# A change to a kernel

A Trainium2 kernel in raw Bass. Each change is traced through the code before it is run; then its result is given, and at the end why.

## The kernel

This version passes the check below. Parts that the changes do not touch are left out, as marked.

~~~python
from contextlib import ExitStack
import concourse.bass as bass
from concourse import mybir
F32 = mybir.dt.float32
I32 = mybir.dt.int32
ALU = mybir.AluOpType
ACT = mybir.ActivationFunctionType
AX = mybir.AxisListType
P = 128
EPS = 1e-5
class Step:
    def __init__(self, count, n, base=0, unroll=1, turn=None):
        self.count, self.n, self.base, self.unroll, self.turn = count, n, base, unroll, turn
    def number(self, k=0):
        return self.n + k if self.turn is None else self.turn * self.unroll + (self.base + self.n + k)
    def least(self, k=0):
        return self.base + self.n + k
    def there(self, k=0):
        return self.turn is not None or 0 <= self.n + k < self.count
    def of(self, size, k=0):
        use, place = divmod(self.n + k, size)
        if self.turn is None:
            return use, place
        return self.turn * (self.unroll // size) + (self.base // size + use), place
    def do(self, stage, k=0, ring=2):
        if self.there(k):
            stage(*self.of(2, k), *(self.of(ring, k) if ring != 2 else ()))
def run(eng, count, loops, behind, body):
    done = 0
    for begin, end, unroll in loops:
        assert begin % unroll == 0 and end % unroll == 0
        for n in range(done, begin):
            body(Step(count, n))
        with eng.Fori(0, (end - begin) // unroll) as turn:
            turn = eng.snap(turn)
            for n in range(unroll):
                body(Step(count, n, begin, unroll, turn))
        done = end
    for n in range(done, count + behind):
        body(Step(count, n))
def gnn_layer(nc, x, src, dst, edge_attr, W1_f, b1_f, W2_f, b2_f, W1_r, b1_r, W2_r, b2_r, Wn1, bn1, Wn2, bn2, out):
    N, D = x.shape
    E = src.shape[0]
    M = W2_f.shape[1]
    assert D == 64 and M == P
    SRC, DST = 0, 1
    JT = 2
    KB = 2 * JT
    NT = -(-E // (P * JT)) * JT
    NB = NT // JT
    PAIRS = NB // 2
    TB = NT // 2
    TAIL = E - (NT - 1) * P
    RING = 4
    LOOK = 3
    EARLY = 4
    assert NB % 2 == 0 and 0 < TAIL < P and TB < P
    SPARE = N
    PAD = SPARE + KB * P
    ROWS = -(-(PAD + 2 * P) // P) * P
    ZC = (ROWS - N) * M // P
    G = 8
    WIN = G * P
    NW = -(-N // WIN)
    NRING = 4
    LASTP = (N - (NW - 1) * WIN) // G
    KEPT = NW // NRING
    MORE = 18
    MORE_FROM = KEPT - MORE
    assert NW % 2 == 0 and N % G == 0 and G * D == 2 * KB * D and 2 * KEPT <= PAIRS and 4 * KEPT <= NB
    table = nc.dram_tensor("table", (ROWS, M), F32, kind="Internal").ap()
    numbers = nc.dram_tensor("numbers", (2, NT * P), I32, kind="Internal").ap()
    behind_nodes = table[N:ROWS, :].rearrange("r m -> (r m)").rearrange("(p c) -> p c", p=P)
    with ExitStack() as ctx:
        def sb(name, shape, dt=F32):
            return ctx.enter_context(nc.sbuf_tensor(name, shape, dt))
        def sem(name):
            return ctx.enter_context(nc.semaphore(name))
        def sems(name):
            return [sem(f"{name}{s}") for s in range(2)]
        bank = [ctx.enter_context(nc.psum_tensor(f"bank{b}", [P, 512], F32)) for b in range(8)]
        ident = sb("ident", [P, P])
# ... lines 83 to 102 left out
        def two(name, shape, dt=F32):
            return [sb(f"{name}{s}", [P] + shape, dt) for s in range(2)]
# ... lines 105 to 125 left out
        before = two("before", [KB])
# ... lines 127 to 129 left out
        to_send = two("to_send", [KB, M])
        nx = [sb(f"nx{p}", [P, G, D]) for p in range(NRING)]
        ntab = [same[p // 2][:, :, :].rearrange("p a b -> p (a b)")[:, p % 2 * G * M:(p % 2 + 1) * G * M]
                for p in range(NRING)]
        all_sums = sb("all_sums", [P, NW, G])
        all_rstd = sb("all_rstd", [P, NW, G])
        ncentred = two("ncentred", [G, D])
        nsquares = two("nsquares", [G, D])
        nvar = two("nvar", [G])
        nstd = two("nstd", [G])
        nh = [sb(f"nh{p}", [P, G, D]) for p in range(NRING)]
        nxh = [nh[2], nh[3], nsquares[0]]
        idle = to_send[0][:, 0:2, :].rearrange("p k m -> p (k m)")
        kept_more = sb("kept_more", [P, MORE, G * D])
        zeros = kept_more[:, 0:2, :].rearrange("p a c -> p (a c)")[:, 0:ZC]
        nturned = two("nturned", [G // 2 * P])
        nhidden = two("nhidden", [G * P])
        nout = ncentred
        s_params = sem("params_in")
        s_wn1h = sem("wn1_h_in")
        s_padded = sem("pad_numbers_written")
        s_ends = sem("ends_in")
        s_numbers = sem("numbers_stored")
        s_zeros = sem("zeros_made")
        s_table0 = sem("behind_nodes_zeroed")
        s_filled = sem("constants_filled")
        s_const = sem("constants_ready")
        s_eps = sem("eps_ready")
        s_rowf = sem("ends_as_float")
        s_b2wide = sem("b2_widened")
        s_setup_pe = sem("setup_products")
        s_setup_ev = sem("setup_copied")
        s_edge_in = sems("edge_in_")
        s_others = sems("others_in_")
        s_gat = [sem(f"gather_at_ready{p}") for p in range(RING)]
        s_got = [sem(f"rows_gathered{p}") for p in range(RING)]
        s_got_even = sems("even_rows_gathered_")
        s_first = sem("gather_first_ready")
        s_paused = sem("pause_done")
        s_sums = sems("sums_ready")
# ... lines 170 to 184 left out
        s_tospare = sems("to_spare_ready")
        s_moved = sems("moved_ready")
        s_sat = sems("scatter_at_ready")
        s_joined = sems("joined")
        s_send = sems("to_send_ready")
        s_added = sems("rows_added")
        s_gathers_begun = sem("gathers_begun")
        s_scatters_begun = sem("scatters_begun")
        s_loads_held = sem("loads_held")
        b_x = [sem(f"b_x_in{p}") for p in range(NRING)]
        b_sums = sems("b_sums_ready")
        b_centred = sems("b_centred_ready")
        b_squared = sems("b_squares_ready")
        b_var = sems("b_var_ready")
        b_std = sems("b_std_ready")
        b_rstd = sems("b_rstd_ready")
        b_h = sems("b_h_ready")
        b_turn = sems("b_transposed")
        b_turned = sems("b_turned_ready")
        b_product = sems("b_product_done")
        b_rows = sems("b_rows_ready")
        b_stored = sems("b_rows_stored")
        e_means = sem("e_scaled_means_ready")
        e_x = [sem(f"e_x_in{p}") for p in range(NRING)]
        e_h = sems("e_h_ready")
        e_xh = sems("e_x_plus_h")
        e_stored = [sem(f"e_x_plus_h_stored{p}") for p in range(NRING - 1)]
        n_x = [sem(f"n_x_plus_h_in{p}") for p in range(NRING - 1)]
        n_tab = [sem(f"n_table_in{p}") for p in range(NRING)]
        n_turned = sems("n_table_transposed")
        n_hidden = sems("n_hidden_ready")
# ... lines 216 to 220 left out
        N_PARAMS = 16
        block = ctx.enter_context(nc.Block())
        def first(i):
            return isinstance(i, int) and i == 0
        def in_ring(w, k):
            place = w.of(NRING, k)[1]
            return not (place == NRING - 1 or place == 1 and MORE_FROM <= w.least(k) // NRING < KEPT)
        def skipped(w, k):
            return MORE if w.of(NRING, k)[1] == 1 and w.least(k) // NRING >= KEPT else 0
        def kept_slot(w, k):
            turn, place = w.of(NRING, k)
            if place == 1:
                return kept_more[:, bass.ds(turn - MORE_FROM, 1), :].rearrange("p a (g d) -> p (a g) d", d=D)
            return got_even[:, bass.ds(2 * turn, 2), :].rearrange("p a (g d) -> p (a g) d", d=D)
        def load_ends(eng, end, a):
            full, rest = TB * P, (TB - 1) // 16 * 16
            eng.wait_ge(s_padded, 2)
            eng.dma_start(ends_int[:, end, 0, :], a[0:full].rearrange("(t p) -> t p", p=P)).then_inc(s_ends, 16)
            eng.dma_start(ends_int[0:rest, end, 1, :],
                          a[full:full + rest * P].rearrange("(t p) -> t p", p=P)).then_inc(s_ends, 16)
            eng.dma_start(ends_int[rest:TB - 1, end, 1, :],
                          a[full + rest * P:E - TAIL].rearrange("(t p) -> t p", p=P)).then_inc(s_ends, 16)
            eng.dma_start(ends_int[TB - 1:TB, end, 1, 0:TAIL],
                          a[E - TAIL:E].rearrange("(t p) -> t p", t=1)).then_inc(s_ends, 16)
        @block.sync
        def _(sp):
            def param(to, of):
                sp.dma_start(to, of).then_inc(s_params, 16)
            def set_up():
                Step(NW, 0).do(load_x_begin, 0, ring=NRING)
                load_ends(sp, SRC, src)
                for half in range(2):
                    sp.dma_start(wn1_h[half * D:(half + 1) * D, half, :], Wn1[M:M + D, :]).then_inc(s_wn1h, 16)
                for k in range(1, 6):
                    Step(NW, 0).do(load_x_begin, k, ring=NRING)
                param(w1_ends[:, 1, :], W1_f[0:2 * D, :])
                param(w1_ends[0:D, 0, :], W1_r[D:2 * D, :])
                param(w1_ends[D:2 * D, 0, :], W1_r[0:D, :])
                param(w1_edge[:, 0, :], W1_r[2 * D:3 * D, :])
                param(w1_edge[:, 1, :], W1_f[2 * D:3 * D, :])
                param(wn2[:, :], Wn2)
                param(b1[:, 0:1], b1_r.rearrange("(p a) -> p a", a=1))
                param(b1[:, 1:2], b1_f.rearrange("(p a) -> p a", a=1))
                param(bn1_col[:, :], bn1.rearrange("(p a) -> p a", a=1))
                for half in range(2):
                    param(bn2_col[half * D:(half + 1) * D, :], bn2.rearrange("(p a) -> p a", a=1))
                sp.wait_ge(s_ends, 8 * 16)
                for end in (SRC, DST):
                    sp.dma_start(numbers[end, :].rearrange("(b t p) -> t b p", b=2, p=P),
                                 ends_int[:, end, :, :]).then_inc(s_numbers, 16)
            def load(i, s):
                last = isinstance(i, int) and i == PAIRS - 1 and s == 1
                first_edge = (2 * i + s) * (JT * P)
                if not first(i):
                    sp.wait_ge(s_turn[s], i)
                    sp.wait_ge(s_same[s], i)
                if last:
                    sp.dma_start(edge_in[s][:, 0, :],
                                 edge_attr[first_edge:first_edge + P, :]).then_inc(s_edge_in[s], 16)
                    sp.dma_start(edge_in[s][0:TAIL, 1, :], edge_attr[first_edge + P:E, :]).then_inc(s_edge_in[s], 16)
                else:
                    sp.dma_start(edge_in[s][:, :, :], edge_attr[bass.ds(first_edge, JT * P), :]
                                 .rearrange("(j p) d -> p j d", p=P)).then_inc(s_edge_in[s], 16)
                for end in (SRC, DST):
                    sp.dma_start(others[s][:, :, end, :],
                                 numbers[end:end + 1, bass.ds(first_edge, JT * P)]
                                 .rearrange("a (j p) -> a j p", p=P).to_broadcast([P, JT, P])
                                 ).then_inc(s_others[s], 16)
            def node_rows(a, i, s):
                return a[bass.ds((2 * i + s) * WIN, WIN), :].rearrange("(p g) d -> p (g d)", g=G)
            def is_last(i, s):
                return isinstance(i, int) and 2 * i + s == NW - 1
            def last_rows(a):
                return a[(NW - 1) * WIN:N, :].rearrange("(p g) d -> p (g d)", g=G)
            def load_window(a, i, s, to, landed):
                if is_last(i, s):
                    sp.dma_start(to[0:LASTP, :], last_rows(a)).then_inc(landed, 16)
                else:
                    sp.dma_start(to, node_rows(a, i, s)).then_inc(landed, 16)
            def store_window(a, i, s, of, stored):
                if is_last(i, s):
                    sp.dma_start(last_rows(a), of[0:LASTP, :]).then_inc(stored, 16)
                else:
                    sp.dma_start(node_rows(a, i, s), of).then_inc(stored, 16)
            def flat(a):
                return a[:, :, :].rearrange("p g d -> p (g d)")
            def load_x_begin(i, s, turn, place):
                if not first(turn):
                    sp.wait_ge(b_centred[s], i - 1)
                load_window(x, i, s, flat(nx[place]), b_x[place])
            def load_x_edge(i, s, turn, place):
                if not first(turn):
                    sp.wait_ge(e_xh[s], i - 1)
                else:
                    sp.wait_ge(b_centred[s], NW // 2)
                load_window(x, i, s, flat(nx[place]), e_x[place])
            def store_rows(i, s):
                sp.wait_ge(b_rows[s], 2 * (i + 1))
                store_window(table[0:N, :], i, s, nhidden[s][:, :], b_stored[s])
            def begin(w):
                w.do(load_x_begin, 6, ring=NRING)
                if w.least() == NW - 1:
                    for k in range(2):
                        Step(NW, 0).do(load_x_edge, k, ring=NRING)
                w.do(store_rows, -1)
                if w.least() == 3:
                    sp.wait_ge(s_numbers, 32)
                    load(0, 0)
                    load(0, 1)
                    sp.wait_ge(s_zeros, 1)
                    sp.dma_start(behind_nodes, zeros).then_inc(s_table0, 16)
            set_up()
            run(sp, NW, [(4, 88, 4)], 1, begin)
            def store_xh(w, k):
                if not w.there(k) or not in_ring(w, k):
                    return
                i, s = w.of(2, k)
                sp.wait_ge(e_xh[s], i + 1)
                place = w.of(NRING, k)[1]
                store_window(out, i, s, flat(nxh[place]), e_stored[place])
            def behind_scatter(i, s):
                if not first(i) and not (isinstance(i, int) and i == 1):
                    sp.wait_ge(s_added[s], 16 * KB * (i - 1))
                    sp.sem_inc(s_loads_held, 1)
            def batch(w):
                w.do(behind_scatter)
                if w.least() >= 2:
                    w.do(load)
                w.do(load_x_edge, 2, ring=NRING)
                store_xh(w, -1)
            run(sp, NB, [(4, MORE_FROM * NRING, 4), (MORE_FROM * NRING, 92, 4)], 1, batch)
            def load_xh(w, k):
                if not w.there(k) or not in_ring(w, k):
                    return
                i, s = w.of(2, k)
                turn, place = w.of(NRING, k)
                if not first(turn):
                    sp.wait_ge(n_out[s], i - 1)
                load_window(out, i, s, flat(nx[place]), n_x[place])
            def load_table(i, s, turn, place):
                if not first(turn):
                    sp.wait_ge(n_turned[s], 2 * (i - 1))
                load_window(table[0:N, :], i, s, ntab[place], n_tab[place])
            def store(i, s):
                sp.wait_ge(n_out[s], i + 1)
                store_window(out, i, s, flat(nout[s]), n_stored[s])
# ... lines 367 to 372 left out
            for s in range(2):
                sp.wait_ge(s_added[s], 16 * KB * PAIRS)
            for k in range(3):
                Step(NW, 0).do(load_table, k, ring=NRING)
            def window(w):
                w.do(load_table, 3, ring=NRING)
                w.do(store, -2)
                if w.least() >= 2:
                    load_xh(w, 2)
# ... lines 382 to 386 left out
        def _(pool):
            for end in (SRC, DST):
                pool.iota(ends_int[:, end, :, :], pattern=[[0, 2], [1, P]], base=PAD + end * P,
                          channel_multiplier=0).then_inc(s_padded, 1)
            pool.iota(spare[:, :], pattern=[[P, KB]], base=SPARE, channel_multiplier=1,
                      allow_small_or_imprecise_dtypes=True).then_inc(s_const, 1)
            pool.memset(ident[:, :], 0.0).then_inc(s_filled, 1)
            pool.memset(from_here[:, :], 1.0).then_inc(s_filled, 1)
            pool.wait_ge(s_filled, 2)
            pool.affine_select(out=ident[:, :], in_=ident[:, :], compare_op=ALU.not_equal, fill=1.0, base=0,
                               pattern=[[-1, P]], channel_multiplier=1).then_inc(s_const, 1)
            pool.affine_select(out=from_here[:, :], in_=from_here[:, :], compare_op=ALU.is_ge, fill=0.0, base=0,
                               pattern=[[1, P]], channel_multiplier=-1).then_inc(s_const, 1)
            def gather(to, numbers, landed, tiles=range(KB)):
                for k in tiles:
                    pool.indirect_dma_start(to[:, k * D:(k + 1) * D], None, x,
                                            bass.IndirectOffsetOnAxis(ap=numbers[:, k:k + 1], axis=0)
                                            ).then_inc(landed, 16)
            def scatter(i, s):
                pool.wait_ge(s_sat[s], i + 1)
                pool.wait_ge(s_send[s], i + 1)
                if s == 1:
                    pool.wait_ge(s_added[0], 16 * KB * (i + 1))
                elif not first(i):
                    pool.wait_ge(s_added[1], 16 * KB * i)
                else:
                    pool.wait_ge(s_table0, 16)
                    for q in range(2):
                        pool.wait_ge(b_stored[q], 16 * (NW // 2))
                pool.sem_inc(s_scatters_begun, 1)
                for k in range(KB):
                    pool.indirect_dma_start(table, bass.IndirectOffsetOnAxis(ap=scatter_at[s][:, k:k + 1], axis=0),
                                            to_send[s][:, k, :], None, compute_op=ALU.add).then_inc(s_added[s], 16)
            def gather_odd(w):
                pair = w.of(2, 2 * LOOK)[0]
                turn, place = w.of(2 * RING, 2 * LOOK)
                place //= 2
                half = w.n % 2
                if isinstance(pair, int) and pair < RING:
                    numbers = gather_first[:, (2 * pair + 1) * KB:(2 * pair + 2) * KB]
                else:
                    numbers = gather_at[place]
                    if half == 0:
                        pool.wait_ge(s_gat[place], turn)
                        pool.wait_ge(s_centred[1], pair - RING + 1)
                        pool.sem_inc(s_gathers_begun, 1)
                gather(got_odd[place][:, 0, :], numbers, s_got[place], range(half * JT, (half + 1) * JT))
            pool.wait_ge(s_first, 1)
            pauses = 0
            for b in range(NB):
                i, s = divmod(b, 2)
                at = gather_first[:, b * KB:(b + 1) * KB]
                for k in range(KB):
# ... lines 440 to 445 left out
                    if pauses:
                        pool.wait_ge(s_paused, pauses)
                    pool.memset(idle, 0.0).then_inc(s_paused, 1)
                    pauses += 1
            def batch(w):
                w.do(scatter)
                if w.there(2 * LOOK):
                    gather_odd(w)
            run(pool, NB, [(8, 88, 2 * RING)], 0, batch)
        @block.scalar
        def _(act):
            def param(to, of):
                act.dma_start(to, of).then_inc(s_params, 16)
            def more_params():
                param(w2[:, 0, :], W2_r)
                param(w2[:, 1, :], W2_f)
                param(wn1_agg[:, :], Wn1[0:M, :])
                param(b2[:, 0:1], b2_r.rearrange("(p a) -> p a", a=1))
                param(b2[:, 1:2], b2_f.rearrange("(p a) -> p a", a=1))
# ... lines 465 to 467 left out
            def square(i, s):
                act.wait_ge(s_centred[s], i + 1)
                if not first(i):
                    act.wait_ge(s_var[s], i)
                act.activation(squares[s][:, :, :], centred[s][:, :, :], ACT.Square,
                               scale=D ** -0.5).then_inc(s_squared[s], 1)
            def root(i, s):
                act.wait_ge(s_var[s], i + 1)
                act.activation(std[s][:, :], var[s][:, :], ACT.Sqrt, bias=eps[:, 0:1]).then_inc(s_std[s], 1)
            def copy_turned(i, s):
                act.wait_ge(s_turn[s], i + 1)
                if not first(i):
                    act.wait_ge(s_l1[s], i)
                act.copy(turned[s][:, :], bank[s][:, 0:JT * P]).then_inc(s_turned[s], 1)
                act.copy(turned_edge[s][:, :], bank[s][0:D, JT * P:2 * JT * P]).then_inc(s_turned[s], 1)
            def relu(i, s):
                act.wait_ge(s_l1[s], i + 1)
                if not first(i):
                    act.wait_ge(s_l2[s], i)
                for end in (SRC, DST):
                    act.activation(hidden[s][:, end, :], bank[2 + s][:, end * JT * P:(end + 1) * JT * P], ACT.Relu,
                                   bias=b1[:, end:end + 1]).then_inc(s_hidden[s], 1)
            def copy_sums(i, s):
                act.wait_ge(s_joined[s], i + 1)
                if not first(i):
                    act.wait_ge(s_added[s], 16 * KB * i)
                elif s == 0:
                    act.wait_ge(s_paused, KB * (PAIRS + LOOK))
                act.copy(to_send[s][:, :, :].rearrange("p k m -> p (k m)"), bank[6 + s][:, :]).then_inc(s_send[s], 1)
            def h_window(w, groups):
                if not w.there():
# ... lines 499 to 512 left out
            def batch(w):
# ... lines 514 to 523 left out
                if w.least() == 0:
                    act.wait_ge(e_means, 1)
                h_window(w, range(G) if fill else range(G // 2, G))
            def square_begin(i, s):
                act.wait_ge(b_centred[s], i + 1)
                if not first(i):
                    act.wait_ge(b_var[s], i)
                act.activation(nsquares[s][:, :, :], ncentred[s][:, :, :], ACT.Square,
                               scale=D ** -0.5).then_inc(b_squared[s], 1)
            def root_begin(i, s):
                act.wait_ge(b_var[s], i + 1)
                act.activation(nstd[s][:, :], nvar[s][:, :], ACT.Sqrt, bias=eps[:, 0:1]).then_inc(b_std[s], 1)
            def copy_begin(i, s):
                act.wait_ge(b_turn[s], i + 1)
                if not first(i):
                    act.wait_ge(b_product[s], i)
                act.copy(nturned[s][:, :], bank[s][:, :]).then_inc(b_turned[s], 1)
            def copy_rows(half):
                def copy(i, s):
                    act.wait_ge(b_product[s], i + 1)
                    if not first(i):
                        act.wait_ge(b_stored[s], 16 * i)
                    act.copy(nhidden[s][:, half * 512:(half + 1) * 512], bank[2 + 2 * s + half][:, :]
                             ).then_inc(b_rows[s], 1)
                return copy
            def begin(w):
                w.do(root_begin, 2)
                w.do(square_begin, 3)
                w.do(copy_begin, 1)
                if w.least() == NW:
                    square(0, 0)
                w.do(copy_rows(0), -1)
                w.do(copy_rows(1), -1)
            for k in range(3):
                Step(NW, 0).do(square_begin, k)
                if k < 2:
                    Step(NW, 0).do(root_begin, k)
                if k == 0:
                    more_params()
                    copy_begin(0, 0)
            run(act, NW, [(4, 92, 4)], 1, begin)
            run(act, NB, [(4, 96, 4)], 2, batch)
            def relu_nodes(i, s):
                act.wait_ge(n_turned[s], 2 * (i + 1))
                if not first(i):
                    act.wait_ge(n_l2[s], i)
                for odd in range(2):
                    act.activation(nhidden[s][:, odd * 512:odd * 512 + 512], bank[2 + 2 * s + odd][:, :], ACT.Relu,
                                   bias=bn1_col[:, 0:1]).then_inc(n_hidden[s], 1)
            def add_bias(i, s):
                act.wait_ge(n_l2[s], i + 1)
                if not first(i):
                    act.wait_ge(n_back[s], i)
                act.activation(nturned[s][:, :], bank[s][:, :], ACT.Identity,
                               bias=bn2_col[:, 0:1]).then_inc(n_biased[s], 1)
            def window(w):
                w.do(relu_nodes)
                w.do(add_bias, -1)
            run(act, NW, [(4, 96, 4)], 1, window)
        @block.tensor
        def _(pe):
# ... lines 585 to 592 left out
            def turn_weights():
                pe.wait_ge(s_params, 16 * N_PARAMS)
                for end in (SRC, DST):
                    last = pe.transpose(bank[7][:, end * M:(end + 1) * M], w2[:, end, :], ident[:, :])
                last.then_inc(s_setup_pe, 1)
            def weight_products():
                pe.wait_ge(s_setup_ev, 3)
                pe.wait_ge(s_b2wide, 2)
                for end in (SRC, DST):
                    pe.matmul(bank[6][:, end * M:(end + 1) * M], w2t[:, end, :], wn1_agg[:, :], start=True, stop=True)
                for end in (SRC, DST):
                    last = pe.matmul(bank[6][:, (2 + end) * M:(3 + end) * M], b2_wide[:, end, :], wn1_agg[:, :],
                                     start=True, stop=True)
                last.then_inc(s_setup_pe, 1)
            def turn_begin(i, s, turn, place):
                pe.wait_ge(b_h[s], i + 1)
                if not first(i):
                    pe.wait_ge(b_turned[s], i)
                for q in range(G // 2):
                    last = pe.transpose(bank[s][:, q * P:(q + 1) * P],
                                        nh[place][:, 2 * q:2 * q + 2, :].rearrange("p g d -> p (g d)"), ident[:, :])
                last.then_inc(b_turn[s], 1)
            def product(i, s):
                pe.wait_ge(b_turned[s], i + 1)
                if not first(i):
                    pe.wait_ge(b_rows[s], 2 * i)
                for q in range(G // 2):
                    half, c = divmod(q * 2 * M, 512)
                    last = pe.matmul(bank[2 + 2 * s + half][:, c:c + 2 * M], nturned[s][:, q * P:(q + 1) * P],
                                     wn1_h[:, :, :].rearrange("p a m -> p (a m)"), start=True, stop=True)
                last.then_inc(b_product[s], 1)
            def begin(w):
                w.do(turn_begin, 1, ring=NRING)
                w.do(product)
                if w.least() == 2:
                    turn_weights()
                if w.least() == 3:
                    weight_products()
# ... lines 631 to 649 left out
            def layer1(i, s):
# ... lines 651 to 653 left out
                elif s == 0:
                    pe.wait_ge(b_rows[0], NW)
                for end in (SRC, DST):
                    c = end * JT * P
# ... lines 658 to 662 left out
            def layer2(i, s):
                if not first(i):
                    pe.wait_ge(s_message[s], i)
                elif s == 0:
                    pe.wait_ge(b_rows[1], NW)
                for end in (SRC, DST):
                    pe.wait_ge(s_hidden[s], 2 * i + 1 + end)
# ... lines 670 to 674 left out
            def join(i, s):
                pe.wait_ge(s_message[s], i + 1)
                pe.wait_ge(s_same[s], i + 1)
                if not first(i):
                    pe.wait_ge(s_send[s], i)
                for k in range(KB):
                    for o in range(k, KB):
                        last = pe.matmul(bank[6 + s][:, k * M:(k + 1) * M], same[s][:, o, k * P:(k + 1) * P],
                                         message[s][:, o, :], start=(o == k), stop=(o == KB - 1))
                last.then_inc(s_joined[s], 1)
            def batch(w):
                w.do(join, -2)
                w.do(turn)
                w.do(layer2, -1)
                w.do(layer1)
            run(pe, NB, [(4, 96, 2)], 2, batch)
            for s in range(2):
                pe.wait_ge(s_send[s], PAIRS)
                pe.wait_ge(s_message[s], PAIRS)
                pe.wait_ge(s_turned[s], 2 * PAIRS)
            def turn_table(i, s, turn, place):
                pe.wait_ge(n_tab[place], 16 * (turn + 1))
# ... lines 697 to 704 left out
            def layer2_nodes(i, s):
                if not first(i):
                    pe.wait_ge(n_biased[s], i)
                pe.wait_ge(n_hidden[s], 2 * (i + 1))
                for c in range(0, 512, 256):
                    for odd in range(2):
                        last = pe.matmul(bank[s][odd * D:(odd + 1) * D, c:c + 256], wn2[:, :],
                                         nhidden[s][:, odd * 512 + c:odd * 512 + c + 256], start=True, stop=True)
                last.then_inc(n_l2[s], 1)
            def turn_back(i, s):
                pe.wait_ge(n_biased[s], i + 1)
                if not first(i):
                    pe.wait_ge(n_out[s], i)
                for q in range(G // 2):
                    last = pe.transpose(bank[6 + s][:, q * P:(q + 1) * P], nturned[s][:, q * P:(q + 1) * P], ident[:, :])
                last.then_inc(n_back[s], 1)
            def window(w):
                w.do(turn_table, ring=NRING)
                w.do(turn_back, -2)
                w.do(layer2_nodes, -1)
            run(pe, NW, [(4, 96, 4)], 2, window)
        @block.vector
        def _(dve):
# ... lines 728 to 730 left out
            def edge_rows():
                dve.wait_ge(s_ends, 8 * 16)
                dve.tensor_copy(ends_row[:, :, :, :], ends_int[:, :, :, :]).then_inc(s_rowf, 1)
            def edge_columns():
                dve.wait_ge(s_setup_pe, 1)
                for end in (SRC, DST):
                    dve.tensor_copy(ends_col[:, :, end], bank[6][:, 2 * end * TB:(2 * end + 2) * TB]
                                    ).then_inc(s_setup_ev, 1)
                dve.wait_ge(s_setup_ev, 2)
                dve.tensor_scalar(gather_first[:, :], ends[:, 0:NB * KB], float(N - 1), None, ALU.min
                                  ).then_inc(s_first, 1)
            def copy_turned_weights():
                dve.wait_ge(s_params, 16 * N_PARAMS)
                for end in (SRC, DST):
                    dve.tensor_copy(b2_wide[:, end, :], b2[:, end:end + 1].to_broadcast([P, P])).then_inc(s_b2wide, 1)
                dve.wait_ge(s_setup_pe, 2)
                dve.tensor_copy(w2t[:, :, :].rearrange("p a m -> p (a m)"), bank[7][:, 0:2 * M]).then_inc(s_setup_ev, 1)
            def copy_weight_products():
                dve.wait_ge(s_setup_pe, 3)
                dve.tensor_copy(w2n[:, :, :].rearrange("p a m -> p (a m)"), bank[6][:, 0:2 * M]).then_inc(s_setup_ev, 1)
                for j in range(JT):
                    dve.tensor_copy(b2n[:, 2 * j:2 * j + 2, :].rearrange("p a m -> p (a m)"),
                                    bank[6][:, 2 * M:4 * M]).then_inc(s_setup_ev, 1)
            ends = ends_col[:, :, :].rearrange("p t e -> p (t e)")
            def gather_rows(w):
                place = w.of(2 * RING, 2 * RING)[1] // 2
                dve.tensor_copy(gather_at[place][:, :], gather_first[:, bass.ds(w.number(2 * RING + 1) * KB, KB)]
                                ).then_inc(s_gat[place], 1)
            def centre(w, k):
                i, s = w.of(2, k)
                if s == 0:
                    rows = got_even[:, bass.ds(i, 1), :]
                    if first(i):
                        dve.wait_ge(s_got_even[0], 16 * KB * EARLY)
                    elif isinstance(i, int) and i == EARLY:
                        dve.wait_ge(s_got_even[1], 16 * KB * (PAIRS - EARLY))
                else:
                    turn, place = w.of(2 * RING, k)
                    rows = got_odd[place // 2][:, :, :]
                    dve.wait_ge(s_got[place // 2], 16 * KB * (turn + 1))
                rows = rows.rearrange("p a (k d) -> p (a k) d", d=D)
                if not first(i):
                    dve.wait_ge(s_h[s], i)
                dve.tensor_reduce(sums[s][:, :], rows, AX.X, ALU.add).then_inc(s_sums[s], 1)
                dve.wait_ge(s_sums[s], i + 1)
                dve.scalar_tensor_tensor(out=centred[s][:, :, :], in0=sums[s][:, :].to_broadcast([P, KB, D]),
                                         scalar=-1.0 / D, in1=rows, op0=ALU.mult, op1=ALU.add
                                         ).then_inc(s_centred[s], 1)
            def match(i, s):
                if not first(i):
                    dve.wait_ge(s_sat[s], i)
                dve.tensor_copy(ids[s][:, :], ends[:, bass.ds((2 * i + s) * KB, KB)]).then_inc(s_ids[s], 1)
                dve.wait_ge(s_ids[s], i + 1)
                dve.wait_ge(s_others[s], 32 * (i + 1))
# ... lines 785 to 792 left out
            def variance(i, s):
                dve.wait_ge(s_squared[s], i + 1)
                dve.tensor_reduce(var[s][:, :], squares[s][:, :, :], AX.X, ALU.add).then_inc(s_var[s], 1)
            def targets(i, s):
                dve.wait_ge(s_same[s], i + 1)
# ... lines 798 to 805 left out
                dve.scalar_tensor_tensor(out=moved[s][:, :], in0=before[s][:, :], scalar=1.0, in1=to_spare[s][:, :],
                                         op0=ALU.min, op1=ALU.mult).then_inc(s_moved[s], 1)
            def aim(i, s):
                dve.wait_ge(s_moved[s], i + 1)
                if not first(i):
                    dve.wait_ge(s_added[s], 16 * KB * i)
                dve.tensor_tensor(scatter_at[s][:, :], moved[s][:, :], ids[s][:, :], ALU.add).then_inc(s_sat[s], 1)
            def messages(i, s):
                dve.wait_ge(s_l2[s], i + 1)
                if not first(i):
                    dve.wait_ge(s_joined[s], i)
                dve.tensor_tensor(message[s][:, :, :].rearrange("p k m -> p (k m)"), bank[4 + s][:, :],
                                  b2n[:, :, :].rearrange("p k m -> p (k m)"), ALU.add).then_inc(s_message[s], 1)
            def normal(i, s):
                dve.wait_ge(s_std[s], i + 1)
                dve.reciprocal(rstd[s][:, :], std[s][:, :]).then_inc(s_rstd[s], 1)
                dve.wait_ge(s_rstd[s], i + 1)
                if not first(i):
                    dve.wait_ge(s_turn[s], i)
                dve.scalar_tensor_tensor(out=h_ends[s][:, :, :], in0=centred[s][:, :, :], scalar=0.0,
                                         in1=rstd[s][:, :].to_broadcast([P, KB, D]), op0=ALU.max, op1=ALU.mult
                                         ).then_inc(s_h[s], 1)
            def batch(w):
                w.do(variance)
                w.do(aim, -2)
                if w.there(1):
                    centre(w, 1)
                w.do(match, -1)
                w.do(normal)
                if w.n % 2 == 0 and w.there(2 * RING):
                    gather_rows(w)
                w.do(targets, -1)
                add_h(w, -1)
                w.do(messages, -1)
            def add_h(w, k):
                if not w.there(k):
                    return
                i, s = w.of(2, k)
                turn, place = w.of(NRING, k)
                dve.wait_ge(e_h[s], i + 1)
                if not in_ring(w, k):
                    to = kept_slot(w, k)
                else:
                    to = nxh[place][:, :, :]
                    if not first(turn):
                        dve.wait_ge(e_stored[place], 16 * (turn - skipped(w, k)))
                dve.tensor_tensor(to, nx[place][:, :, :], nh[s][:, :, :], ALU.add).then_inc(e_xh[s], 1)
            def of_window(a, i, s):
                return a[:, bass.ds(2 * i + s, 1), :].rearrange("p a g -> p (a g)")
            def sum_begin(i, s, turn, place):
                dve.wait_ge(b_x[place], 16 * (turn + 1))
                dve.tensor_reduce(of_window(all_sums, i, s), nx[place][:, :, :], AX.X, ALU.add).then_inc(b_sums[s], 1)
            def centre_begin(i, s, turn, place):
                dve.wait_ge(b_sums[s], i + 1)
                if not first(i):
                    dve.wait_ge(b_h[s], i)
                of_all = of_window(all_sums, i, s)
                dve.scalar_tensor_tensor(out=ncentred[s][:, :, :], in0=of_all.to_broadcast([P, G, D]),
                                         scalar=-1.0 / D, in1=nx[place][:, :, :], op0=ALU.mult, op1=ALU.add
                                         ).then_inc(b_centred[s], 1)
            def variance_begin(i, s):
                dve.wait_ge(b_squared[s], i + 1)
                dve.tensor_reduce(nvar[s][:, :], nsquares[s][:, :, :], AX.X, ALU.add).then_inc(b_var[s], 1)
            def invert_begin(i, s):
                dve.wait_ge(b_std[s], i + 1)
                dve.reciprocal(of_window(all_rstd, i, s), nstd[s][:, :]).then_inc(b_rstd[s], 1)
            def normal_begin(i, s, turn, place):
                dve.wait_ge(b_rstd[s], i + 1)
                of_all = of_window(all_rstd, i, s)
                if not first(turn):
                    dve.wait_ge(b_turn[s], i - 1)
                dve.scalar_tensor_tensor(out=nh[place][:, :, :], in0=ncentred[s][:, :, :], scalar=0.0,
                                         in1=of_all.to_broadcast([P, G, D]), op0=ALU.max, op1=ALU.mult
                                         ).then_inc(b_h[s], 1)
            def begin(w):
                w.do(sum_begin, 3, ring=NRING)
                w.do(variance_begin, 2)
                w.do(centre_begin, 3, ring=NRING)
                w.do(invert_begin, 2)
                w.do(normal_begin, 2, ring=NRING)
                if w.least() == 3:
                    copy_turned_weights()
                if w.least() == 92:
                    copy_weight_products()
            for k in range(3):
                Step(NW, 0).do(sum_begin, k, ring=NRING)
                Step(NW, 0).do(centre_begin, k, ring=NRING)
                if k == 0:
                    edge_rows()
                if k < 2:
                    Step(NW, 0).do(variance_begin, k)
                    if k == 0:
                        edge_columns()
                    Step(NW, 0).do(invert_begin, k)
                    Step(NW, 0).do(normal_begin, k, ring=NRING)
            dve.memset(zeros, 0.0).then_inc(s_zeros, 1)
            run(dve, NW, [(4, 92, 4)], 0, begin)
            centre(Step(NB, 0), 0)
            dve.wait_ge(s_setup_ev, 6)
            dve.wait_ge(s_const, 5)
            dve.wait_ge(s_table0, 16)
            for s in range(2):
                dve.wait_ge(b_rstd[s], NW // 2)
                dve.wait_ge(b_turn[s], NW // 2)
            dve.scalar_tensor_tensor(out=all_sums[:, :, :], in0=all_sums[:, :, :], scalar=-1.0 / D,
                                     in1=all_rstd[:, :, :], op0=ALU.mult, op1=ALU.mult).then_inc(e_means, 1)
            assert 2 * EARLY == 8
            run(dve, NB, [(8, MORE_FROM * NRING, 2 * RING), (MORE_FROM * NRING, 88, 2 * RING)], 2, batch)
            def output(w, k):
                if not w.there(k):
                    return
                i, s = w.of(2, k)
                turn, place = w.of(NRING, k)
                if in_ring(w, k):
                    dve.wait_ge(n_x[place], 16 * (turn + 1 - skipped(w, k)))
                    xh = nx[place][:, :, :]
                else:
                    xh = kept_slot(w, k)
                dve.wait_ge(n_back[s], i + 1)
# ... lines 925 to 930 left out
_INS = ['x', 'src', 'dst', 'edge_attr_64', 'L0_gnn_W1_f', 'L0_gnn_b1_f', 'L0_gnn_W2_f', 'L0_gnn_b2_f',
        'L0_gnn_W1_r', 'L0_gnn_b1_r', 'L0_gnn_W2_r', 'L0_gnn_b2_r', 'L0_gnn_Wn1', 'L0_gnn_bn1', 'L0_gnn_Wn2',
        'L0_gnn_bn2']
def kernel(**inputs):
# ... lines 935 to 940 left out
    for name in _INS:
        a = _np.ascontiguousarray(inputs[name])
        arrays[f"in_{name}"] = a
        args.append(nc.dram_tensor(f"in_{name}", a.shape, _mybir.dt.from_np(a.dtype), kind="ExternalInput").ap())
    out = nc.dram_tensor("out_x", inputs["x"].shape, _mybir.dt.float32, kind="ExternalOutput").ap()
# ... lines 946 to 949 left out
~~~

## The check

Each version is built for the chip and then run in the instruction-level simulator with its race detector on. The run must end, and the outputs must be finite and agree with the reference within bounds. A version can fail by a data race, a semaphore race, a deadlock, NaN or inf, wrong values, a read of memory that it has not written, or a refusal by the build. The simulator fills memory that was never written with NaN and refuses most reads of bytes that still belong to an earlier tile. The race detector takes semaphore waits and drains, with what follows from them, as order. Queue order serves between TensorE's matmuls and transposes, except in the row-tile case below; on another engine it does not order a compute instruction's write after an earlier compute instruction's read, whatever the distance. It also counts as data races, when nothing orders them, two engines on one PSUM bank and 32-partition quadrant, reads included; two matmuls from different row tiles of one tiling mode into one bank and quadrant; and two Pool instructions in which different Q7 cores both read or both write the same 16 partitions, the cores being counted from each operand's start partition. A wait on an engine's compute instruction covers its earlier compute instructions. Most reads of SBUF or PSUM bytes last written under another tensor's name are refused, padding included.

## Change 1, to the kernel above

~~~diff
--- before.py
+++ after.py
@@ -63,11 +63,12 @@
     WIN = G * P
     NW = -(-N // WIN)
     NRING = 4
-    LASTP = (N - (NW - 1) * WIN) // G
+    LASTP = (N - (NW - 2) * WIN) // (2 * G)
+    XRING = 8
     KEPT = NW // NRING
     MORE = 18
     MORE_FROM = KEPT - MORE
-    assert NW % 2 == 0 and N % G == 0 and G * D == 2 * KB * D and 2 * KEPT <= PAIRS and 4 * KEPT <= NB
+    assert NW % 2 == 0 and N % (2 * G) == 0 and G * D == 2 * KB * D and 2 * KEPT <= PAIRS and 4 * KEPT <= NB
     table = nc.dram_tensor("table", (ROWS, M), F32, kind="Internal").ap()
     numbers = nc.dram_tensor("numbers", (2, NT * P), I32, kind="Internal").ap()
     behind_nodes = table[N:ROWS, :].rearrange("r m -> (r m)").rearrange("(p c) -> p c", p=P)
@@ -141,7 +142,9 @@
         nxh = [nh[2], nh[3], nsquares[0]]
         idle = to_send[0][:, 0:2, :].rearrange("p k m -> p (k m)")
         kept_more = sb("kept_more", [P, MORE, G * D])
-        zeros = kept_more[:, 0:2, :].rearrange("p a c -> p (a c)")[:, 0:ZC]
+        rows_pair = [kept_more[:, 4 * p:4 * p + 4, :].rearrange("p a c -> p (a c)") for p in range(XRING // 2)]
+        x_pair = ntab
+        zeros = kept_more[:, 16:18, :].rearrange("p a c -> p (a c)")[:, 0:ZC]
         nturned = two("nturned", [G // 2 * P])
         nhidden = two("nhidden", [G * P])
         nout = ncentred
@@ -191,7 +194,7 @@
         s_gathers_begun = sem("gathers_begun")
         s_scatters_begun = sem("scatters_begun")
         s_loads_held = sem("loads_held")
-        b_x = [sem(f"b_x_in{p}") for p in range(NRING)]
+        b_x = [sem(f"b_x_pair_in{p}") for p in range(XRING // 2)]
         b_sums = sems("b_sums_ready")
         b_centred = sems("b_centred_ready")
         b_squared = sems("b_squares_ready")
@@ -203,7 +206,7 @@
         b_turned = sems("b_turned_ready")
         b_product = sems("b_product_done")
         b_rows = sems("b_rows_ready")
-        b_stored = sems("b_rows_stored")
+        b_stored = [sem(f"b_rows_pair_stored{p}") for p in range(XRING // 2)]
         e_means = sem("e_scaled_means_ready")
         e_x = [sem(f"e_x_in{p}") for p in range(NRING)]
         e_h = sems("e_h_ready")
@@ -247,12 +250,13 @@
             def param(to, of):
                 sp.dma_start(to, of).then_inc(s_params, 16)
             def set_up():
-                Step(NW, 0).do(load_x_begin, 0, ring=NRING)
+                for s in range(2):
+                    load_window(x, 0, s, x_pair[0][:, s * G * D:(s + 1) * G * D], b_x[0])
                 load_ends(sp, SRC, src)
                 for half in range(2):
                     sp.dma_start(wn1_h[half * D:(half + 1) * D, half, :], Wn1[M:M + D, :]).then_inc(s_wn1h, 16)
-                for k in range(1, 6):
-                    Step(NW, 0).do(load_x_begin, k, ring=NRING)
+                for k in range(2, XRING, 2):
+                    Step(NW, 0).do(load_x_begin, k, ring=XRING)
                 param(w1_ends[:, 1, :], W1_f[0:2 * D, :])
                 param(w1_ends[0:D, 0, :], W1_r[D:2 * D, :])
                 param(w1_ends[D:2 * D, 0, :], W1_r[0:D, :])
@@ -286,43 +290,42 @@
                                  numbers[end:end + 1, bass.ds(first_edge, JT * P)]
                                  .rearrange("a (j p) -> a j p", p=P).to_broadcast([P, JT, P])
                                  ).then_inc(s_others[s], 16)
-            def node_rows(a, i, s):
-                return a[bass.ds((2 * i + s) * WIN, WIN), :].rearrange("(p g) d -> p (g d)", g=G)
-            def is_last(i, s):
-                return isinstance(i, int) and 2 * i + s == NW - 1
-            def last_rows(a):
-                return a[(NW - 1) * WIN:N, :].rearrange("(p g) d -> p (g d)", g=G)
+            def is_last(i):
+                return isinstance(i, int) and i == NW // 2 - 1
+            def pair_rows(a, i):
+                rows = a[(NW - 2) * WIN:N, :] if is_last(i) else a[bass.ds(i * (2 * WIN), 2 * WIN), :]
+                return rows.rearrange("(p h g) d -> p h (g d)", h=2, g=G)
+            def parts(i):
+                return LASTP if is_last(i) else P
             def load_window(a, i, s, to, landed):
-                if is_last(i, s):
-                    sp.dma_start(to[0:LASTP, :], last_rows(a)).then_inc(landed, 16)
-                else:
-                    sp.dma_start(to, node_rows(a, i, s)).then_inc(landed, 16)
+                sp.dma_start(to[0:parts(i), :], pair_rows(a, i)[:, s, :]).then_inc(landed, 16)
             def store_window(a, i, s, of, stored):
-                if is_last(i, s):
-                    sp.dma_start(last_rows(a), of[0:LASTP, :]).then_inc(stored, 16)
-                else:
-                    sp.dma_start(node_rows(a, i, s), of).then_inc(stored, 16)
+                sp.dma_start(pair_rows(a, i)[:, s, :], of[0:parts(i), :]).then_inc(stored, 16)
             def flat(a):
                 return a[:, :, :].rearrange("p g d -> p (g d)")
             def load_x_begin(i, s, turn, place):
                 if not first(turn):
-                    sp.wait_ge(b_centred[s], i - 1)
-                load_window(x, i, s, flat(nx[place]), b_x[place])
+                    for q in range(2):
+                        sp.wait_ge(b_centred[q], i - XRING // 2 + 1)
+                sp.dma_start(x_pair[place // 2][0:parts(i), :], pair_rows(x, i).rearrange("p h c -> p (h c)")
+                             ).then_inc(b_x[place // 2], 16)
             def load_x_edge(i, s, turn, place):
                 if not first(turn):
                     sp.wait_ge(e_xh[s], i - 1)
-                else:
-                    sp.wait_ge(b_centred[s], NW // 2)
                 load_window(x, i, s, flat(nx[place]), e_x[place])
-            def store_rows(i, s):
-                sp.wait_ge(b_rows[s], 2 * (i + 1))
-                store_window(table[0:N, :], i, s, nhidden[s][:, :], b_stored[s])
+            def store_rows(i, s, turn, place):
+                for q in range(2):
+                    sp.wait_ge(b_rows[q], 2 * (i + 1))
+                sp.dma_start(pair_rows(table[0:N, :], i).rearrange("p h c -> p (h c)"),
+                             rows_pair[place // 2][0:parts(i), :]).then_inc(b_stored[place // 2], 16)
             def begin(w):
-                w.do(load_x_begin, 6, ring=NRING)
+                if w.n % 2 == 0:
+                    w.do(load_x_begin, XRING, ring=XRING)
                 if w.least() == NW - 1:
                     for k in range(2):
                         Step(NW, 0).do(load_x_edge, k, ring=NRING)
-                w.do(store_rows, -1)
+                if w.n % 2 == 0:
+                    w.do(store_rows, -2, ring=XRING)
                 if w.least() == 3:
                     sp.wait_ge(s_numbers, 32)
                     load(0, 0)
@@ -330,7 +333,7 @@
                     sp.wait_ge(s_zeros, 1)
                     sp.dma_start(behind_nodes, zeros).then_inc(s_table0, 16)
             set_up()
-            run(sp, NW, [(4, 88, 4)], 1, begin)
+            run(sp, NW, [(XRING, 88, XRING)], 1, begin)
             def store_xh(w, k):
                 if not w.there(k) or not in_ring(w, k):
                     return
@@ -411,8 +414,8 @@
                     pool.wait_ge(s_added[1], 16 * KB * i)
                 else:
                     pool.wait_ge(s_table0, 16)
-                    for q in range(2):
-                        pool.wait_ge(b_stored[q], 16 * (NW // 2))
+                    for q in range(XRING // 2):
+                        pool.wait_ge(b_stored[q], 16 * len(range(q, NW // 2, XRING // 2)))
                 pool.sem_inc(s_scatters_begun, 1)
                 for k in range(KB):
                     pool.indirect_dma_start(table, bass.IndirectOffsetOnAxis(ap=scatter_at[s][:, k:k + 1], axis=0),
@@ -539,12 +542,12 @@
                     act.wait_ge(b_product[s], i)
                 act.copy(nturned[s][:, :], bank[s][:, :]).then_inc(b_turned[s], 1)
             def copy_rows(half):
-                def copy(i, s):
+                def copy(i, s, turn, place):
                     act.wait_ge(b_product[s], i + 1)
-                    if not first(i):
-                        act.wait_ge(b_stored[s], 16 * i)
-                    act.copy(nhidden[s][:, half * 512:(half + 1) * 512], bank[2 + 2 * s + half][:, :]
-                             ).then_inc(b_rows[s], 1)
+                    if not first(turn):
+                        act.wait_ge(b_stored[place // 2], 16 * turn)
+                    c = (2 * s + half) * 512
+                    act.copy(rows_pair[place // 2][:, c:c + 512], bank[2 + 2 * s + half][:, :]).then_inc(b_rows[s], 1)
                 return copy
             def begin(w):
                 w.do(root_begin, 2)
@@ -552,8 +555,8 @@
                 w.do(copy_begin, 1)
                 if w.least() == NW:
                     square(0, 0)
-                w.do(copy_rows(0), -1)
-                w.do(copy_rows(1), -1)
+                w.do(copy_rows(0), -1, ring=XRING)
+                w.do(copy_rows(1), -1, ring=XRING)
             for k in range(3):
                 Step(NW, 0).do(square_begin, k)
                 if k < 2:
@@ -561,7 +564,7 @@
                 if k == 0:
                     more_params()
                     copy_begin(0, 0)
-            run(act, NW, [(4, 92, 4)], 1, begin)
+            run(act, NW, [(XRING, 88, XRING)], 1, begin)
             run(act, NB, [(4, 96, 4)], 2, batch)
             def relu_nodes(i, s):
                 act.wait_ge(n_turned[s], 2 * (i + 1))
@@ -852,16 +855,22 @@
                 dve.tensor_tensor(to, nx[place][:, :, :], nh[s][:, :, :], ALU.add).then_inc(e_xh[s], 1)
             def of_window(a, i, s):
                 return a[:, bass.ds(2 * i + s, 1), :].rearrange("p a g -> p (a g)")
+            def x_window(place):
+                half = place % 2
+                return x_pair[place // 2][:, half * G * D:(half + 1) * G * D].rearrange("p (g d) -> p g d", d=D)
             def sum_begin(i, s, turn, place):
-                dve.wait_ge(b_x[place], 16 * (turn + 1))
-                dve.tensor_reduce(of_window(all_sums, i, s), nx[place][:, :, :], AX.X, ALU.add).then_inc(b_sums[s], 1)
+                if first(turn) and place < 2:
+                    dve.wait_ge(b_x[0], 16 * (s + 1))
+                else:
+                    dve.wait_ge(b_x[place // 2], 16 * (turn + 2 if place < 2 else turn + 1))
+                dve.tensor_reduce(of_window(all_sums, i, s), x_window(place), AX.X, ALU.add).then_inc(b_sums[s], 1)
             def centre_begin(i, s, turn, place):
                 dve.wait_ge(b_sums[s], i + 1)
                 if not first(i):
                     dve.wait_ge(b_h[s], i)
                 of_all = of_window(all_sums, i, s)
                 dve.scalar_tensor_tensor(out=ncentred[s][:, :, :], in0=of_all.to_broadcast([P, G, D]),
-                                         scalar=-1.0 / D, in1=nx[place][:, :, :], op0=ALU.mult, op1=ALU.add
+                                         scalar=-1.0 / D, in1=x_window(place), op0=ALU.mult, op1=ALU.add
                                          ).then_inc(b_centred[s], 1)
             def variance_begin(i, s):
                 dve.wait_ge(b_squared[s], i + 1)
@@ -878,9 +887,9 @@
                                          in1=of_all.to_broadcast([P, G, D]), op0=ALU.max, op1=ALU.mult
                                          ).then_inc(b_h[s], 1)
             def begin(w):
-                w.do(sum_begin, 3, ring=NRING)
+                w.do(sum_begin, 3, ring=XRING)
                 w.do(variance_begin, 2)
-                w.do(centre_begin, 3, ring=NRING)
+                w.do(centre_begin, 3, ring=XRING)
                 w.do(invert_begin, 2)
                 w.do(normal_begin, 2, ring=NRING)
                 if w.least() == 3:
@@ -888,8 +897,8 @@
                 if w.least() == 92:
                     copy_weight_products()
             for k in range(3):
-                Step(NW, 0).do(sum_begin, k, ring=NRING)
-                Step(NW, 0).do(centre_begin, k, ring=NRING)
+                Step(NW, 0).do(sum_begin, k, ring=XRING)
+                Step(NW, 0).do(centre_begin, k, ring=XRING)
                 if k == 0:
                     edge_rows()
                 if k < 2:
@@ -899,7 +908,7 @@
                     Step(NW, 0).do(invert_begin, k)
                     Step(NW, 0).do(normal_begin, k, ring=NRING)
             dve.memset(zeros, 0.0).then_inc(s_zeros, 1)
-            run(dve, NW, [(4, 92, 4)], 0, begin)
+            run(dve, NW, [(XRING, 88, XRING)], 0, begin)
             centre(Step(NB, 0), 0)
             dve.wait_ge(s_setup_ev, 6)
             dve.wait_ge(s_const, 5)
~~~

### Trace

1. The diff, hunk by hunk.
- Constants: `LASTP` is now per pair of windows, `XRING = 8`, and the assert needs N % 16 == 0.
- Buffers: `rows_pair` has four views of `kept_more` (slots 0–15), `x_pair = ntab` has four views of `same`, and `zeros` moves to slots 16–17.
- Semaphores: `b_x` and `b_stored` become four each, one per pair place.
- `set_up`: pair 0 is loaded by two DMAs onto `b_x[0]`; pairs 1–3 by one DMA each.
- Row helpers: `pair_rows` interleaves the two windows of a pair by partition.
- `load_x_begin`, `store_rows`: one DMA per pair. `load_x_edge`: the first-turn wait goes.
- SP, ACT and DVE `begin` loops become (8, 88, 8). The Pool's first scatter waits on four `b_stored`. `copy_rows` writes `rows_pair`. `sum_begin` and `centre_begin` read `x_window`.

2. Sizes. N is not printed. The loop bounds fit N = 100000 and NW = 98, which are used below as the working example. KEPT = 24 and MORE_FROM = 6. LASTP = (100000 − 98304)/16 = 106, at most 128. There are 49 pairs, and pair 48 is the last. ROWS − N is 864 there, so ZC = 864 fits the 1024 elements of slots 16–17. `rows_pair[3]` ends at slot 15, so `zeros` overlaps none of the four.

3. Layout. Row = base + 16p + 8h + g. `store_rows` writes "p h c -> p (h c)", and `copy_rows` puts window half s at `c = (2 * s + half) * 512`, that is 1024s + 512·half in 2048 columns. G·M = 1024, so they match. `load_window` for x, out and table uses `pair_rows(a, i)[:, s, :]`, the same permutation in every phase, so `all_sums` and `all_rstd`, indexed by window, still describe the same nodes.

4. Loop trips on SP. At n = 0, k = 8 loads pair 4 with turn 1, place 0, and waits both `b_centred` at 4 − 4 + 1 = 1: pair 0's windows. In the loop, relative n = 0 on turn 0 gives pair 8 and a wait of 5: pair 4 is centred. The last loop load is 86 + 8 = 94, pair 47. At n = 88 in the tail, pair 48 is a Python int, so the partial form is taken. Stores with k = −2: n = 2 stores pair 0, n = 98 stores pair 48. On relative n = 0, divmod(−2, 8) = (−1, 6), so turn 0, place 6, pair 3. The tests `least() == 3`, `92`, `NW - 1` and `NW` all fall outside 8..87. These counts agree.

5. Can the pair scheme deadlock? SP at step n needs windows n and n+1 centred, then rows n−2 and n−1. DVE at step n sums window n+3, loaded long before. Step 2's store needs ACT's copies of windows 0 and 1, which need only products and already issued loads. ACT waits `b_stored[place // 2]` at 16·turn, a store four pairs earlier. No cycle appears in the printed lines.

6. Reuse of `rows_pair`. ACT rewrites a place after `b_stored`. Later `add_h` writes `kept_more` on DVE from turn 6. Is it ordered after the table stores? The first Pool scatter waits `b_stored[q]` at 16·13, 16·12, 16·12, 16·12, which sums to 49 pairs. `aim` waits `s_added` from i = 1 on, well before window 25. So the stores are finished, and the zeros store is covered by `s_table0`.

7. Reuse of `same`. `match` (partly left out) writes it on DVE after `centre_begin` read it there, and queue order does not order that on DVE. DVE first waits `b_rstd[s]` at 49, whose chain runs through root, variance, square and `b_centred`, so every x read is complete. All bytes stay under the tensor `same`. What other setup uses of `same` lie in left-out lines is not known.

8. `nx` without its first-turn wait. No begin-phase instruction reads or writes `nx` any more; its first writer is `load_x_edge`, and `e_xh` guards later turns. The partial last windows, 96 and 97, use places 0 and 1, fully written earlier. `nhidden` is first written by `relu_nodes`, all 1024 columns, before `layer2_nodes`. These close.

9. Operands. ACT copies PSUM to SBUF in fp32. DMAs touch only SBUF and DRAM. `x_window` is an fp32 view with partitions on dim 0. Nothing new is illegal, and no SBUF tensor is added.

10. `b_x` totals. Pair 0 adds 32 to `b_x[0]`; each later pair adds 16. For turn 12, place 0, the wait is 16·14, and the sum is 2 + 12 = 14 increments. Pair 47 at turn 11, place 6, waits 16·12. Later loads of a place follow `b_centred` of both windows, hence follow the earlier waits on that semaphore, so at most one DMA per place is then in flight.

11. The exception is the first pair. `set_up` issues back to back:
`load_window(x, 0, s, x_pair[0][:, s * G * D:(s + 1) * G * D], b_x[0])` for s = 0 and 1, with no wait between. DVE's first step then does
`dve.wait_ge(b_x[0], 16 * (s + 1))`, which for s = 0 is 16. Does 16 mean that half 0 landed? The total available is 32 from two unordered DMAs. The second may complete first and supply the 16, or both may give part of it. The Trainium skill, in "DMA: Bandwidth & Descriptors", states that completion is not FIFO per issuing engine, and that two DMAs in flight sharing one semaphore let a wait pass before the first has landed. Being on SP's one queue is no remedy. Nothing earlier on DVE orders `sum_begin(0)` after half 0's DMA.

12. Comparison with printed shared semaphores: `s_ends` is waited at 8·16, `s_numbers` at 32, `s_others` at 32(i+1), and `s_params` at all 16 parameters. Each waits for the whole group in flight. The early even rows even have a semaphore of their own. The s = 0 wait asks for a part of a group. For s = 1 the wait of 32 is complete, but it comes after `sum_begin(0)` and `centre_begin(0)` have read.

13. Weighing. Ring arithmetic, layout and reuse hold. The fault is the wait of 16 on `b_x[0]`, which either of two concurrent DMAs can meet; it is reached at DVE's first sum. It is also a possible unordered read of `x_pair[0]`, but the ambiguous wait comes first. The forecast is a semaphore race, with a pass remaining possible only if the detector takes two DMAs of one queue as ordered.

Verdict before the run: it fails with a semaphore race (chance of passing: 24 in 100).

### Result

The version failed with a semaphore race.

~~~text
SemaphoreRace: DVE (I-4241) waits for semaphore $177 b_x_pair_in0 >= 16, which can be met by SP (I-52) (incremented it to 16) and also by SP (I-53) (incremented it to 32): on hardware the wait may pass after either.
~~~

## Trying a fix

Step 11 found this fault. The 16 that DVE awaits on `b_x_pair_in0` can come from SP's I-52 or I-53, the two half loads of pair 0. Each half needs its own semaphore; waiting for 32 would give up the early start on window 0.

~~~diff
--- before.py
+++ after.py
@@ -196,4 +196,5 @@
         s_loads_held = sem("loads_held")
         b_x = [sem(f"b_x_pair_in{p}") for p in range(XRING // 2)]
+        b_x_first = sem("b_x_first_in")
         b_sums = sems("b_sums_ready")
         b_centred = sems("b_centred_ready")
@@ -252,5 +253,5 @@
             def set_up():
                 for s in range(2):
-                    load_window(x, 0, s, x_pair[0][:, s * G * D:(s + 1) * G * D], b_x[0])
+                    load_window(x, 0, s, x_pair[0][:, s * G * D:(s + 1) * G * D], b_x[0] if s else b_x_first)
                 load_ends(sp, SRC, src)
                 for half in range(2):
@@ -860,8 +861,8 @@
                 return x_pair[place // 2][:, half * G * D:(half + 1) * G * D].rearrange("p (g d) -> p g d", d=D)
             def sum_begin(i, s, turn, place):
-                if first(turn) and place < 2:
-                    dve.wait_ge(b_x[0], 16 * (s + 1))
+                if first(turn) and place == 0:
+                    dve.wait_ge(b_x_first, 16)
                 else:
-                    dve.wait_ge(b_x[place // 2], 16 * (turn + 2 if place < 2 else turn + 1))
+                    dve.wait_ge(b_x[place // 2], 16 * (turn + 1))
                 dve.tensor_reduce(of_window(all_sums, i, s), x_window(place), AX.X, ALU.add).then_inc(b_sums[s], 1)
             def centre_begin(i, s, turn, place):
~~~

Window 0 now waits for its own load alone. On `b_x[0]`, window 1's 16 can come only from half 1, since pair 4's load follows both centred windows of pair 0; window 8 then needs 32, and every later turn one more 16. The patch takes one more semaphore, which should fit in the 256 on the core, of which some are reserved. The larger risk is a use of `same` in left-out setup lines, or another fault the first one hid. A pass is more likely than not. Chance of passing: 82 in 100.

The patched version passed the check.

The pass confirms that the split load of pair 0 and the pair ring work with a semaphore for window 0 alone; the patched version was not run on a chip. The patch cures the fault: window 0's sum waits for its own load and still needs nothing of window 1's. It gives up no overlap and no part of the change, at the price of one semaphore. The uses of `same` in left-out setup lines, named as a risk, raised no fault.

## Why change 1 failed

The deciding rule is in the message, and the Trainium skill's DMA page supports it: DMAs of one queue need not complete in order, and two in flight on one semaphore can satisfy a partial wait early. A chip could therefore sum stale bytes, though no chip run of this kernel is shown. In the earlier kernel `b_x[place]` gave each window in flight its own semaphore.

The trace in hindsight. Step 11 decided it, and step 12's comparison with waits for whole groups supports it.

Step 8's "No begin-phase instruction reads or writes `nx` any more" is false as worded: SP's `begin` issues `load_x_edge` for k = 0 and 1 at `least() == NW - 1`, which writes `nx`. The conclusion stands, since no begin-phase compute touches it.

Step 10's 14 increments at turn 12 recount correctly for the failing version; in the patched version `b_x[0]` has 13 by then, and the wait is 16·13. Step 6's 13 + 12 + 12 + 12 = 49 holds too. Step 13's condition, that the detector might order two DMAs of one queue, is settled against it for these two loads and the wait of 16.

The patched version keeps the pair ring, so the simulator also accepts the code that steps 5 to 8 judge. Step 2's N is an assumed example, and step 7 leans on the partly unseen `match`.

To carry over. When DMAs share a semaphore, as the two halves of a ring's split first entry do here, check each wait on it. An increment that a wait does not count must be ordered after the wait, or after the increments that it does count. Otherwise the wait names no one DMA, even when all come from one queue.
